# A change to a kernel

A Trainium2 kernel in raw Bass. Each change is traced through the code before it is run; then its result is given, and at the end why.

## The inputs

From the reference program:

~~~python
kernel_name = 'mk_dlrm_tower_d1_rec_r8_60d7e8'
~~~

The reference program's inputs, by name, type and shape:

~~~text
r_dense_features: float32 [512, 128]
ids: int32 [512, 26]
tbl_0: float32 [1000, 128]
tbl_1: float32 [125000, 128]
tbl_2: float32 [1250, 128]
tbl_3: float32 [12500, 128]
tbl_4: float32 [1000, 128]
tbl_5: float32 [1250, 128]
tbl_6: float32 [1250, 128]
tbl_7: float32 [12500, 128]
tbl_8: float32 [1000, 128]
tbl_9: float32 [1000, 128]
tbl_10: float32 [1000, 128]
tbl_11: float32 [1000, 128]
tbl_12: float32 [1250, 128]
tbl_13: float32 [1000, 128]
tbl_14: float32 [1000, 128]
tbl_15: float32 [12500, 128]
tbl_16: float32 [12500, 128]
tbl_17: float32 [1250, 128]
tbl_18: float32 [1000, 128]
tbl_19: float32 [1250, 128]
tbl_20: float32 [1250, 128]
tbl_21: float32 [12500, 128]
tbl_22: float32 [1250, 128]
tbl_23: float32 [12500, 128]
tbl_24: float32 [1000, 128]
tbl_25: float32 [1250, 128]
W_top1: float32 [607, 512]
b_top1: float32 [512]
W_top2: float32 [512, 256]
b_top2: float32 [256]
W_top3: float32 [256, 1]
~~~

## The kernel

This version passes the check below.

~~~python
from contextlib import ExitStack
import numpy as np
import concourse.bass as bass
from concourse import mybir
P = 128
BATCH = 512
D = 128
TABLES = 26
ROWS = [1000, 125000, 1250, 12500, 1000, 1250, 1250, 12500, 1000, 1000, 1000, 1000, 1250,
        1000, 1000, 12500, 12500, 1250, 1000, 1250, 1250, 12500, 1250, 12500, 1000, 1250]
FEATURES = TABLES + 1
HIDDEN1, HIDDEN2 = 512, 256
UNIT_BLOCKS1, UNIT_BLOCKS2 = HIDDEN1 // P, HIDDEN2 // P
HALF_BLOCKS1 = UNIT_BLOCKS1 // 2
SHORT = min(ROWS)
ONE_HOT = [f for f in range(TABLES) if ROWS[f] == SHORT][:9]
GATHERED = [f for f in range(TABLES) if f not in ONE_HOT]
ROW_PARTS = 125
CHUNKS = SHORT // ROW_PARTS
NQ, NG = len(ONE_HOT), len(GATHERED)
TILE = P
TILES = BATCH // TILE
SLOTS = FEATURES
FEATURE_OF_SLOT = [0] + [f + 1 for f in ONE_HOT] + [f + 1 for f in GATHERED]
SAMPLES_AT_ONCE = 4
QUADRANT = P // SAMPLES_AT_ONCE
GROUPS = TILE // SAMPLES_AT_ONCE
HALF_GROUPS = GROUPS // 2
JLOW = 3
JQ = SLOTS // JLOW
KEPT = [JLOW * (jq + 1) - 1 for jq in range(JQ)]
PAIR_AT = [sum(KEPT[:jq]) for jq in range(JQ)]
PAIR_ROWS = sum(KEPT)
GATHERS_PER_BANK = 4
GATHER_LOTS = [list(range(k, min(k + GATHERS_PER_BANK, NG))) for k in range(0, NG, GATHERS_PER_BANK)]
LOTS = len(GATHER_LOTS)
FILL_BANKS = 3
WARM_PRODUCTS = 13
RAW_RING, SPLIT_RING, ONE_HOT_RING, IDS_RING = 3, 2, 2, 3
C_IDENT, C_BASE, C_B1, C_B2, C_W3 = 0, P, P + 1, P + 5, P + 7
C_END = C_W3 + 2
def pair_rows():
    rows = np.full((PAIR_ROWS, JLOW), -1)
    for jq in range(JQ):
        for jj in range(JLOW):
            j = JLOW * jq + jj
            for i in range(j):
                a, b = sorted((FEATURE_OF_SLOT[i], FEATURE_OF_SLOT[j]))
                rows[PAIR_AT[jq] + i, jj] = D + a * (FEATURES - 1) - a * (a - 1) // 2 + b - a - 1
    return rows
def stages():
    def fills(t, lots):
        return [("gather", t, lot) for lot in lots]
    lots = range(LOTS)
    order = []
    early = fills(0, lots)
    for q in range(NQ):
        order.append(("one_hot", q))
        if q >= 1 and early:
            order.append(early.pop(0))
    order += early + fills(1, lots[:2])
    order += [("gram", 0, 0), ("gram", 0, 1), *fills(1, lots[2:]), *fills(2, lots[:2]), ("turn", 0),
              ("gram", 1, 0), ("layer1", 0, 0), ("gram", 1, 1), ("layer1", 0, 1), *fills(2, lots[2:3]),
              ("turn", 1), ("layer2", 0, 0), *fills(2, lots[3:]), ("layer2", 0, 1),
              ("gram", 2, 0), ("layer3", 0), ("layer1", 1, 0), ("gram", 2, 1), ("layer1", 1, 1), *fills(3, lots[:1]),
              ("turn", 2), ("layer2", 1, 0), *fills(3, lots[1:2]), ("layer2", 1, 1), *fills(3, lots[2:3]),
              ("layer3", 1), ("layer1", 2, 0), ("layer1", 2, 1), *fills(3, lots[3:]),
              ("gram", 3, 0), ("gram", 3, 1), ("layer2", 2, 0), ("layer2", 2, 1), ("turn", 3), ("layer3", 2),
              ("layer1", 3, 0), ("layer1", 3, 1), ("layer2", 3, 0), ("layer2", 3, 1), ("layer3", 3)]
    return order
STAGES = stages()
FILLS = [s for s in STAGES if s[0] in ("one_hot", "gather")]
def fills_with(q):
    return FILLS.index(("one_hot", q)) + 1
def copier(k):
    at = STAGES.index(FILLS[k])
    before = [s[0] for s in STAGES[:at] if s[0] in ("gram", "turn")]
    return "dve" if before and before[-1] == "turn" and k % 2 else "act"
def copies_until(engine, last):
    return sum(copier(k) == engine for k in range(last + 1))
def before_in_bank(k):
    return k - FILL_BANKS if k >= FILL_BANKS else None
def last_fill_of(tile):
    return max(k for k, f in enumerate(FILLS) if f[0] == "one_hot" or f[1] == tile)
def dlrm_tower(nc, ids_gather, ids_one_hot, dense_t, tables, w_pairs, w_dense, w2, small, out):
    f32, f32r, i32 = mybir.dt.float32, mybir.dt.float32r, mybir.dt.int32
    ALU = mybir.AluOpType
    ACT = mybir.ActivationFunctionType
    with ExitStack() as ctx:
        def sb(name, shape, dtype=f32):
            return ctx.enter_context(nc.sbuf_tensor(name, shape, dtype))
        def bank(name):
            return ctx.enter_context(nc.psum_tensor(name, [P, 512], f32))
        def sem(name):
            return ctx.enter_context(nc.semaphore(name))
        gather_ids = sb("gather_ids", [P, TILES * NG], i32)
        gathered = sb("gathered", [P, TILES, NG, D])
        spread_ids = sb("spread_ids", [P, IDS_RING, BATCH], i32)
        shifted_ids = sb("shifted_ids", [P, SPLIT_RING, BATCH])
        table_raw = sb("table_raw", [P, RAW_RING, CHUNKS, D])
        table_hi = sb("table_hi", [P, SPLIT_RING, CHUNKS, D], f32r)
        table_lo = sb("table_lo", [P, SPLIT_RING, CHUNKS, D], f32r)
        one_hot = sb("one_hot", [P, ONE_HOT_RING, CHUNKS, BATCH], f32r)
        dense = sb("dense", [P, BATCH])
        columns = sb("columns", [P, BATCH, SLOTS])
        gram = sb("gram", [P, SLOTS, QUADRANT])
        packed = sb("packed", [P, JLOW, PAIR_ROWS])
        pairs = sb("pairs", [PAIR_ROWS, JLOW, TILE])
        w_pairs_sb = sb("w_pairs_sb", [PAIR_ROWS, JLOW, HIDDEN1])
        w_dense_parts = sb("w_dense_parts", [P, 2, HIDDEN1])
        w_dense_sum = sb("w_dense_sum", [P, HIDDEN1])
        w2_sb = sb("w2_sb", [P, UNIT_BLOCKS1, HIDDEN2])
        hidden1 = sb("hidden1", [P, UNIT_BLOCKS1, TILE])
        hidden2 = sb("hidden2", [P, UNIT_BLOCKS2, TILE])
        consts = sb("consts", [P, C_END])
        warm = sb("warm", [P, BATCH], mybir.dt.bfloat16)
        warm_out = sb("warm_out", [P, 1])
        y = sb("y", [P, TILES])
        ident = consts[:, C_IDENT:C_IDENT + P]
        fill_bank = [bank(f"fill_bank{b}") for b in range(FILL_BANKS)]
        gram_banks = ctx.enter_context(nc.psum_tensor("gram_banks", [P, 2, 512], f32))
        pairs_bank = bank("pairs_bank")
        layer_bank = [bank("layer_bank0"), bank("layer_bank1")]
        gather_ids_in = sem("gather_ids_in")
        consts_in = sem("consts_in")
        dense_in = sem("dense_in")
        spread_ids_in = [sem(f"spread_ids_in{r}") for r in range(IDS_RING)]
        table_in = [sem(f"table_in{r}") for r in range(RAW_RING)]
        rows_in = [[sem(f"rows_in{t}_{lot}") for lot in range(LOTS)] for t in range(TILES)]
        w_pairs_in = sem("w_pairs_in")
        w_dense_in = sem("w_dense_in")
        w2_in = sem("w2_in")
        warm_ready = sem("warm_ready")
        shifted_ready = sem("shifted_ready")
        hi_ready = sem("hi_ready")
        lo_ready = sem("lo_ready")
        one_hot_ready = sem("one_hot_ready")
        fill_done = sem("fill_done")
        copied = {"act": sem("copied_by_act"), "dve": sem("copied_by_dve")}
        dense_slot_ready = sem("dense_slot_ready")
        gram_pads_ready = sem("gram_pads_ready")
        gram_done = sem("gram_done")
        gram_turned = sem("gram_turned")
        pairs_packed = sem("pairs_packed")
        pairs_done = sem("pairs_done")
        pairs_copied = sem("pairs_copied")
        w_dense_ready = sem("w_dense_ready")
        layer1_done = sem("layer1_done")
        hidden1_ready = [sem("hidden1_ready0"), sem("hidden1_ready1")]
        layer2_done = sem("layer2_done")
        hidden2_ready = [sem("hidden2_ready0"), sem("hidden2_ready1")]
        layer3_done = sem("layer3_done")
        y_ready = sem("y_ready")
        out_written = sem("out_written")
        block = ctx.enter_context(nc.Block())
        @block.sync
        def _(sp):
            def load_table(q):
                table = tables[ONE_HOT[q]].rearrange("(p c) d -> p (c d)", c=CHUNKS)
                even = ROW_PARTS // 16 * 16
                dst = table_raw[:, q % RAW_RING].rearrange("p c d -> p (c d)")
                if q >= RAW_RING:
                    sp.wait_ge(lo_ready, q - RAW_RING + 1)
                sp.dma_start(dst[0:even, :], table[0:even, :]).then_inc(table_in[q % RAW_RING], 16)
                sp.dma_start(dst[even:ROW_PARTS, :],
                             table[even:ROW_PARTS, :]).then_inc(table_in[q % RAW_RING], 16)
            def load_spread_ids(q):
                if q >= IDS_RING:
                    sp.wait_ge(shifted_ready, q - IDS_RING + 1)
                sp.dma_start(spread_ids[:, q % IDS_RING, :], ids_one_hot[q:q + 1, :].partition_broadcast(P)
                             ).then_inc(spread_ids_in[q % IDS_RING], 16)
            sp.dma_start(gather_ids[:], ids_gather).then_inc(gather_ids_in, 16)
            for q in range(NQ):
                load_spread_ids(q)
                if q == 0:
                    sp.dma_start(consts[:], small).then_inc(consts_in, 16)
                load_table(q)
                if q == 1:
                    sp.dma_start(dense[:], dense_t).then_inc(dense_in, 16)
                if q == 3:
                    sp.dma_start(w_dense_parts[:], w_dense).then_inc(w_dense_in, 16)
                if q == 4:
                    sp.dma_start(w_pairs_sb[:], w_pairs).then_inc(w_pairs_in, 16)
                    sp.dma_start(w2_sb[:], w2).then_inc(w2_in, 16)
            sp.wait_ge(y_ready, TILES)
            sp.dma_start(out, y[:]).then_inc(out_written, 16)
            sp.wait_ge(out_written, 16)
        @block.gpsimd
        def _(pool):
            pool.wait_ge(gather_ids_in, 16)
            for t in range(TILES):
                for lot, members in enumerate(GATHER_LOTS):
                    for k in members:
                        at = t * NG + k
                        pool.indirect_dma_start(
                            out=gathered[:, t, k, :], out_offset=None, in_=tables[GATHERED[k]],
                            in_offset=bass.IndirectOffsetOnAxis(ap=gather_ids[:, at:at + 1], axis=0),
                        ).then_inc(rows_in[t][lot], 16)
        def fill_copy(k):
            kind, *of = FILLS[k]
            if kind == "one_hot":
                return columns[:, :, 1 + of[0]], fill_bank[k % FILL_BANKS][:, :]
            t, lot = of
            members = GATHER_LOTS[lot]
            slot = 1 + NQ + members[0]
            src = fill_bank[k % FILL_BANKS][:, 0:len(members) * TILE].rearrange("p (f n) -> p n f", n=TILE)
            return columns[:, t * TILE:(t + 1) * TILE, slot:slot + len(members)], src
        @block.scalar
        def _(act):
            copy = nc.scalar.copy
            act.wait_ge(warm_ready, 1)
            nc.scalar.activation(warm_out[:], warm[:, 0:1], ACT.Identity)
            def shift(q):
                act.wait_ge(spread_ids_in[q % IDS_RING], 16 * (q // IDS_RING + 1))
                if q >= SPLIT_RING:
                    act.wait_ge(one_hot_ready, CHUNKS * (q - SPLIT_RING + 1))
                nc.scalar.activation(shifted_ids[0:ROW_PARTS, q % SPLIT_RING],
                                     spread_ids[0:ROW_PARTS, q % IDS_RING], ACT.Identity,
                                     bias=consts[0:ROW_PARTS, C_BASE:C_BASE + 1]).then_inc(shifted_ready, 1)
            def split_hi(q):
                act.wait_ge(table_in[q % RAW_RING], 32 * (q // RAW_RING + 1))
                if q >= SPLIT_RING:
                    act.wait_ge(fill_done, fills_with(q - SPLIT_RING))
                copy(table_hi[0:ROW_PARTS, q % SPLIT_RING],
                     table_raw[0:ROW_PARTS, q % RAW_RING]).then_inc(hi_ready, 1)
            act.wait_ge(consts_in, 16)
            for q in range(2):
                shift(q)
                split_hi(q)
            act.wait_ge(dense_in, 16)
            copy(columns[:, :, 0], dense[:]).then_inc(dense_slot_ready, 1)
            for stage, *of in STAGES:
                if stage in ("one_hot", "gather"):
                    k = FILLS.index((stage, *of))
                    ahead = of[0] + 2 if stage == "one_hot" and of[0] + 2 < NQ else None
                    if ahead is not None:
                        shift(ahead)
                    if copier(k) == "act":
                        act.wait_ge(fill_done, k + 1)
                        copy(*fill_copy(k)).then_inc(copied["act"], 1)
                    if ahead is not None:
                        split_hi(ahead)
                elif stage == "turn":
                    act.wait_ge(pairs_done, of[0] + 1)
                    copy(pairs[:].rearrange("c j n -> c (j n)"),
                         pairs_bank[0:PAIR_ROWS, 0:JLOW * TILE]).then_inc(pairs_copied, 1)
                elif stage == "layer1" and of[1] == 0:
                    act.wait_ge(layer1_done, 2 * of[0] + 1)
                    for m in range(HALF_BLOCKS1):
                        last = nc.scalar.activation(
                            hidden1[:, m, :], layer_bank[0][:, m * TILE:(m + 1) * TILE], ACT.Relu,
                            bias=consts[:, C_B1 + m:C_B1 + m + 1])
                    last.then_inc(hidden1_ready[0], 1)
                elif stage == "layer2" and of[1] == 0:
                    act.wait_ge(layer2_done, 2 * of[0] + 1)
                    nc.scalar.activation(hidden2[:, 0, :], layer_bank[0][:, 0:TILE], ACT.Relu,
                                         bias=consts[:, C_B2:C_B2 + 1]).then_inc(hidden2_ready[0], 1)
                elif stage == "layer3":
                    act.wait_ge(layer3_done, of[0] + 1)
                    copy(y[:, of[0]:of[0] + 1], layer_bank[1][:, 0:1]).then_inc(y_ready, 1)
        @block.vector
        def _(dve):
            copy = nc.vector.tensor_copy
            nc.vector.memset(warm[:], 0.0).then_inc(warm_ready, 1)
            nc.vector.memset(gram_banks[:], 0.0).then_inc(gram_pads_ready, 1)
            for q in range(NQ):
                dve.wait_ge(shifted_ready, q + 1)
                if q >= ONE_HOT_RING:
                    dve.wait_ge(fill_done, fills_with(q - ONE_HOT_RING))
                for c in range(CHUNKS):
                    nc.vector.tensor_scalar(
                        one_hot[0:ROW_PARTS, q % ONE_HOT_RING, c, :], shifted_ids[0:ROW_PARTS, q % SPLIT_RING],
                        float(c), None, ALU.is_equal).then_inc(one_hot_ready, 1)
                dve.wait_ge(hi_ready, q + 1)
                nc.vector.tensor_tensor(
                    table_lo[0:ROW_PARTS, q % SPLIT_RING], table_raw[0:ROW_PARTS, q % RAW_RING],
                    table_hi[0:ROW_PARTS, q % SPLIT_RING].bitcast(f32), ALU.subtract).then_inc(lo_ready, 1)
            dve.wait_ge(consts_in, 16)
            dve.wait_ge(w_dense_in, 16)
            nc.vector.tensor_tensor(w_dense_sum[:], w_dense_parts[:, 0, :], w_dense_parts[:, 1, :],
                                    ALU.add).then_inc(w_dense_ready, 1)
            for stage, *of in STAGES:
                if stage in ("one_hot", "gather"):
                    k = FILLS.index((stage, *of))
                    if copier(k) == "dve":
                        dve.wait_ge(fill_done, k + 1)
                        copy(*fill_copy(k)).then_inc(copied["dve"], 1)
                elif stage == "gram" and of[1] == 1:
                    dve.wait_ge(gram_done, 2 * of[0] + 2)
                    nc.vector.transpose(
                        gram[:], gram_banks[:, :, 0:HALF_GROUPS * SLOTS].rearrange(
                            "p h (g j) -> p j h g", j=SLOTS)).then_inc(gram_turned, 1)
                    dve.wait_ge(gram_turned, of[0] + 1)
                    for jq in range(JQ):
                        last = copy(packed[:, :, PAIR_AT[jq]:PAIR_AT[jq] + KEPT[jq]],
                                    gram[:, JLOW * jq:JLOW * (jq + 1), 0:KEPT[jq]])
                    last.then_inc(pairs_packed, 1)
                elif stage == "layer1" and of[1] == 1:
                    dve.wait_ge(layer1_done, 2 * of[0] + 2)
                    for m in range(HALF_BLOCKS1):
                        at = HALF_BLOCKS1 + m
                        last = nc.vector.tensor_scalar(
                            hidden1[:, at, :], layer_bank[1][:, m * TILE:(m + 1) * TILE],
                            consts[:, C_B1 + at:C_B1 + at + 1], 0.0, ALU.add, ALU.max)
                    last.then_inc(hidden1_ready[1], 1)
                elif stage == "layer2" and of[1] == 1:
                    dve.wait_ge(layer2_done, 2 * of[0] + 2)
                    nc.vector.tensor_scalar(hidden2[:, 1, :], layer_bank[1][:, 0:TILE],
                                            consts[:, C_B2 + 1:C_B2 + 2], 0.0, ALU.add,
                                            ALU.max).then_inc(hidden2_ready[1], 1)
        @block.tensor
        def _(pe):
            def bank_free(k):
                n = before_in_bank(k)
                if n is not None:
                    pe.wait_ge(copied[copier(n)], copies_until(copier(n), n))
            def multiply_table(k, q):
                bank_free(k)
                pe.wait_ge(hi_ready, q + 1)
                for c in range(CHUNKS):
                    pe.wait_ge(one_hot_ready, q * CHUNKS + c + 1)
                    nc.tensor.matmul(fill_bank[k % FILL_BANKS][:], table_hi[0:ROW_PARTS, q % SPLIT_RING, c, :],
                                     one_hot[0:ROW_PARTS, q % ONE_HOT_RING, c, :],
                                     start=(c == 0), stop=False)
                pe.wait_ge(lo_ready, q + 1)
                for c in range(CHUNKS):
                    last = nc.tensor.matmul(fill_bank[k % FILL_BANKS][:], table_lo[0:ROW_PARTS, q % SPLIT_RING, c, :],
                                            one_hot[0:ROW_PARTS, q % ONE_HOT_RING, c, :],
                                            start=False, stop=(c == CHUNKS - 1))
                last.then_inc(fill_done, 1)
            def turn_rows(k, t, lot):
                bank_free(k)
                members = GATHER_LOTS[lot]
                if t == 0 and lot == 0:
                    pe.wait_ge(consts_in, 16)
                pe.wait_ge(rows_in[t][lot], 16 * len(members))
                for n, f in enumerate(members):
                    last = nc.tensor.transpose(fill_bank[k % FILL_BANKS][:, n * TILE:(n + 1) * TILE],
                                               gathered[:, t, f, :], ident)
                last.then_inc(fill_done, 1)
            def dot_products(t, half):
                if t == 0 and half == 0:
                    pe.wait_ge(dense_slot_ready, 1)
                    pe.wait_ge(gram_pads_ready, 1)
                if half == 0:
                    for who in ("act", "dve"):
                        count = copies_until(who, last_fill_of(t))
                        if count:
                            pe.wait_ge(copied[who], count)
                if t and half == 0:
                    pe.wait_ge(gram_turned, t)
                for g in range(HALF_GROUPS):
                    for s in range(SAMPLES_AT_ONCE):
                        n = t * TILE + s * GROUPS + half * HALF_GROUPS + g
                        last = nc.tensor.matmul(
                            gram_banks[s * QUADRANT:s * QUADRANT + SLOTS, half, g * SLOTS:(g + 1) * SLOTS],
                            columns[:, n, :], columns[:, n, :], start=True, stop=True)
                last.then_inc(gram_done, 1)
            def turn_pairs(t):
                pe.wait_ge(pairs_packed, t + 1)
                if t:
                    pe.wait_ge(pairs_copied, t)
                for jj in range(JLOW):
                    last = nc.tensor.transpose(pairs_bank[0:PAIR_ROWS, jj * TILE:(jj + 1) * TILE],
                                               packed[:, jj, :], ident)
                last.then_inc(pairs_done, 1)
            def layer1(t, half):
                if half == 0 and t == 0:
                    pe.wait_ge(w_dense_ready, 1)
                    pe.wait_ge(w_pairs_in, 16)
                if t:
                    pe.wait_ge(hidden2_ready[half], t)
                    if half == 1:
                        pe.wait_ge(y_ready, t)
                for m in range(HALF_BLOCKS1):
                    units = slice((half * HALF_BLOCKS1 + m) * P, (half * HALF_BLOCKS1 + m + 1) * P)
                    sums = layer_bank[half][:, m * TILE:(m + 1) * TILE]
                    nc.tensor.matmul(sums, w_dense_sum[:, units], dense[:, t * TILE:(t + 1) * TILE],
                                     start=True, stop=False)
                    if half == 0 and m == 0:
                        pe.wait_ge(pairs_copied, t + 1)
                    for jj in range(JLOW):
                        last = nc.tensor.matmul(sums, w_pairs_sb[:, jj, units], pairs[:, jj, :],
                                                start=False, stop=(jj == JLOW - 1))
                last.then_inc(layer1_done, 1)
            def layer2(t, half):
                if t == 0 and half == 0:
                    pe.wait_ge(w2_in, 16)
                for k in range(UNIT_BLOCKS1):
                    if half == 0 and k % HALF_BLOCKS1 == 0:
                        pe.wait_ge(hidden1_ready[k // HALF_BLOCKS1], t + 1)
                    last = nc.tensor.matmul(layer_bank[half][:, 0:TILE],
                                            w2_sb[:, k, half * P:(half + 1) * P], hidden1[:, k, :],
                                            start=(k == 0), stop=(k == UNIT_BLOCKS1 - 1))
                last.then_inc(layer2_done, 1)
            def layer3(t):
                for half in range(2):
                    pe.wait_ge(hidden2_ready[half], t + 1)
                for k in range(UNIT_BLOCKS2):
                    last = nc.tensor.matmul(layer_bank[1][:, 0:1], hidden2[:, k, :],
                                            consts[:, C_W3 + k:C_W3 + k + 1],
                                            start=(k == 0), stop=(k == UNIT_BLOCKS2 - 1))
                last.then_inc(layer3_done, 1)
            pe.wait_ge(warm_ready, 1)
            for _ in range(WARM_PRODUCTS):
                nc.tensor.matmul(pairs_bank[:], warm[:, 0:P], warm[:], start=True, stop=True)
            for stage, *of in STAGES:
                if stage == "one_hot":
                    multiply_table(FILLS.index((stage, *of)), *of)
                elif stage == "gather":
                    turn_rows(FILLS.index((stage, *of)), *of)
                elif stage == "gram":
                    dot_products(*of)
                elif stage == "turn":
                    turn_pairs(*of)
                elif stage == "layer1":
                    layer1(*of)
                elif stage == "layer2":
                    layer2(*of)
                elif stage == "layer3":
                    layer3(*of)
def kernel(**inputs):
    import concourse.bacc as bacc
    from concourse.bass_utils import run_bass_kernel_spmd
    x = {name: np.ascontiguousarray(a) for name, a in inputs.items()}
    ids = x["ids"]
    w1 = x["W_top1"]
    padded = np.concatenate([w1, np.zeros((1, HIDDEN1), w1.dtype)])
    small = np.zeros((P, C_END), np.float32)
    small[:, C_IDENT:C_IDENT + P] = np.eye(P, dtype=np.float32)
    small[:, C_BASE] = np.arange(P) * -CHUNKS
    small[:, C_B1:C_B2] = x["b_top1"].reshape(-1, P).T
    small[:, C_B2:C_W3] = x["b_top2"].reshape(-1, P).T
    small[:, C_W3:C_END] = x["W_top3"].reshape(-1, P).T
    arrays = {
        "ids_gather": ids[:, GATHERED].reshape(TILES, TILE, NG).transpose(1, 0, 2).reshape(P, TILES * NG),
        "ids_one_hot": ids[:, ONE_HOT].T,
        "dense_t": x["r_dense_features"].T,
        "w_pairs": padded[pair_rows()],
        "w_dense": np.stack([w1[0:D], w1[-D:]], axis=1),
        "w2": x["W_top2"].reshape(UNIT_BLOCKS1, P, HIDDEN2).transpose(1, 0, 2),
        "small": small,
    }
    arrays |= {f"tbl_{f}": x[f"tbl_{f}"] for f in range(TABLES)}
    arrays = {name: np.ascontiguousarray(a) for name, a in arrays.items()}
    nc = bacc.Bacc("TRN2", target_bir_lowering=False, num_devices=1)
    d = {name: nc.dram_tensor(name, a.shape, mybir.dt.from_np(a.dtype), kind="ExternalInput").ap()
         for name, a in arrays.items()}
    out = nc.dram_tensor("out", (P, TILES), mybir.dt.float32, kind="ExternalOutput").ap()
    dlrm_tower(nc, d["ids_gather"], d["ids_one_hot"], d["dense_t"],
               [d[f"tbl_{f}"] for f in range(TABLES)], d["w_pairs"], d["w_dense"], d["w2"], d["small"], out)
    r = run_bass_kernel_spmd(nc, [arrays], core_ids=[0])
    return np.ascontiguousarray(r.results[0]["out"].T).reshape(BATCH, 1)
~~~

## The check

Each version is built for the chip and then run in the instruction-level simulator with its race detector on. The run must end, and the outputs must be finite and agree with the reference within bounds. A version can fail by a data race, a semaphore race, a deadlock, NaN or inf, wrong values, a read of memory that it has not written, or a refusal by the build. The simulator fills memory that was never written with NaN and refuses most reads of bytes that still belong to an earlier tile.

## Change 1, to the kernel above

~~~diff
--- before.py
+++ after.py
@@ -35,6 +35,7 @@
 GATHER_LOTS = [list(range(k, min(k + GATHERS_PER_BANK, NG))) for k in range(0, NG, GATHERS_PER_BANK)]
 LOTS = len(GATHER_LOTS)
 FILL_BANKS = 3
+OUTPUTS_AT = HALF_BLOCKS1 * TILE
 WARM_PRODUCTS = 13
 RAW_RING, SPLIT_RING, ONE_HOT_RING, IDS_RING = 3, 2, 2, 3
 C_IDENT, C_BASE, C_B1, C_B2, C_W3 = 0, P, P + 1, P + 5, P + 7
@@ -58,15 +59,17 @@
         order.append(("one_hot", q))
         if q >= 1 and early:
             order.append(early.pop(0))
+    def layer1(t, *blocks):
+        return [("layer1", t, m) for m in blocks]
     order += early + fills(1, lots[:2])
     order += [("gram", 0, 0), ("gram", 0, 1), *fills(1, lots[2:]), *fills(2, lots[:2]), ("turn", 0),
-              ("gram", 1, 0), ("layer1", 0, 0), ("gram", 1, 1), ("layer1", 0, 1), *fills(2, lots[2:3]),
+              ("gram", 1, 0), *layer1(0, 0, 1), ("gram", 1, 1), *layer1(0, 2, 3), *fills(2, lots[2:3]),
               ("turn", 1), ("layer2", 0, 0), *fills(2, lots[3:]), ("layer2", 0, 1),
-              ("gram", 2, 0), ("layer3", 0), ("layer1", 1, 0), ("gram", 2, 1), ("layer1", 1, 1), *fills(3, lots[:1]),
+              ("gram", 2, 0), ("layer3", 0), *layer1(1, 0, 1), ("gram", 2, 1), *layer1(1, 2, 3), *fills(3, lots[:1]),
               ("turn", 2), ("layer2", 1, 0), *fills(3, lots[1:2]), ("layer2", 1, 1), *fills(3, lots[2:3]),
-              ("layer3", 1), ("layer1", 2, 0), ("layer1", 2, 1), *fills(3, lots[3:]),
+              *layer1(2, 0, 1), ("layer3", 1), *layer1(2, 2), *fills(3, lots[3:4]), *layer1(2, 3), *fills(3, lots[4:]),
               ("gram", 3, 0), ("gram", 3, 1), ("layer2", 2, 0), ("layer2", 2, 1), ("turn", 3), ("layer3", 2),
-              ("layer1", 3, 0), ("layer1", 3, 1), ("layer2", 3, 0), ("layer2", 3, 1), ("layer3", 3)]
+              *layer1(3, 0, 1, 2, 3), ("layer2_both", 3), ("layer3", 3)]
     return order
 STAGES = stages()
 FILLS = [s for s in STAGES if s[0] in ("one_hot", "gather")]
@@ -121,6 +124,17 @@
         gram_banks = ctx.enter_context(nc.psum_tensor("gram_banks", [P, 2, 512], f32))
         pairs_bank = bank("pairs_bank")
         layer_bank = [bank("layer_bank0"), bank("layer_bank1")]
+        def layer1_sums(t, m):
+            half, at = divmod(m, HALF_BLOCKS1)
+            if t == TILES - 1:
+                return (layer_bank[half] if at == 0 else fill_bank[half])[:, 0:TILE]
+            return layer_bank[half][:, at * TILE:(at + 1) * TILE]
+        def layer2_sums(t, half):
+            if t == TILES - 1:
+                return [fill_bank[2][:, 0:TILE], gram_banks[:, 0, 0:TILE]][half]
+            return layer_bank[half][:, 0:TILE]
+        def sums_complete(t, m):
+            return UNIT_BLOCKS1 * t + (m if t == TILES - 1 else m // HALF_BLOCKS1 * HALF_BLOCKS1 + 1) + 1
         gather_ids_in = sem("gather_ids_in")
         consts_in = sem("consts_in")
         dense_in = sem("dense_in")
@@ -182,7 +196,7 @@
                 if q == 4:
                     sp.dma_start(w_pairs_sb[:], w_pairs).then_inc(w_pairs_in, 16)
                     sp.dma_start(w2_sb[:], w2).then_inc(w2_in, 16)
-            sp.wait_ge(y_ready, TILES)
+            sp.wait_ge(y_ready, 1)
             sp.dma_start(out, y[:]).then_inc(out_written, 16)
             sp.wait_ge(out_written, 16)
         @block.gpsimd
@@ -244,20 +258,17 @@
                     act.wait_ge(pairs_done, of[0] + 1)
                     copy(pairs[:].rearrange("c j n -> c (j n)"),
                          pairs_bank[0:PAIR_ROWS, 0:JLOW * TILE]).then_inc(pairs_copied, 1)
-                elif stage == "layer1" and of[1] == 0:
-                    act.wait_ge(layer1_done, 2 * of[0] + 1)
-                    for m in range(HALF_BLOCKS1):
-                        last = nc.scalar.activation(
-                            hidden1[:, m, :], layer_bank[0][:, m * TILE:(m + 1) * TILE], ACT.Relu,
-                            bias=consts[:, C_B1 + m:C_B1 + m + 1])
-                    last.then_inc(hidden1_ready[0], 1)
-                elif stage == "layer2" and of[1] == 0:
+                elif stage == "layer1" and of[1] < HALF_BLOCKS1:
+                    t, m = of
+                    act.wait_ge(layer1_done, sums_complete(t, m))
+                    nc.scalar.activation(hidden1[:, m, :], layer1_sums(t, m), ACT.Relu,
+                                         bias=consts[:, C_B1 + m:C_B1 + m + 1]).then_inc(hidden1_ready[0], 1)
+                elif stage == "layer2_both" or stage == "layer2" and of[1] == 0:
                     act.wait_ge(layer2_done, 2 * of[0] + 1)
-                    nc.scalar.activation(hidden2[:, 0, :], layer_bank[0][:, 0:TILE], ACT.Relu,
+                    nc.scalar.activation(hidden2[:, 0, :], layer2_sums(of[0], 0), ACT.Relu,
                                          bias=consts[:, C_B2:C_B2 + 1]).then_inc(hidden2_ready[0], 1)
-                elif stage == "layer3":
-                    act.wait_ge(layer3_done, of[0] + 1)
-                    copy(y[:, of[0]:of[0] + 1], layer_bank[1][:, 0:1]).then_inc(y_ready, 1)
+            act.wait_ge(layer3_done, TILES)
+            copy(y[:], layer_bank[1][:, OUTPUTS_AT:OUTPUTS_AT + TILES]).then_inc(y_ready, 1)
         @block.vector
         def _(dve):
             copy = nc.vector.tensor_copy
@@ -295,17 +306,15 @@
                         last = copy(packed[:, :, PAIR_AT[jq]:PAIR_AT[jq] + KEPT[jq]],
                                     gram[:, JLOW * jq:JLOW * (jq + 1), 0:KEPT[jq]])
                     last.then_inc(pairs_packed, 1)
-                elif stage == "layer1" and of[1] == 1:
-                    dve.wait_ge(layer1_done, 2 * of[0] + 2)
-                    for m in range(HALF_BLOCKS1):
-                        at = HALF_BLOCKS1 + m
-                        last = nc.vector.tensor_scalar(
-                            hidden1[:, at, :], layer_bank[1][:, m * TILE:(m + 1) * TILE],
-                            consts[:, C_B1 + at:C_B1 + at + 1], 0.0, ALU.add, ALU.max)
-                    last.then_inc(hidden1_ready[1], 1)
-                elif stage == "layer2" and of[1] == 1:
+                elif stage == "layer1" and of[1] >= HALF_BLOCKS1:
+                    t, m = of
+                    dve.wait_ge(layer1_done, sums_complete(t, m))
+                    nc.vector.tensor_scalar(
+                        hidden1[:, m, :], layer1_sums(t, m),
+                        consts[:, C_B1 + m:C_B1 + m + 1], 0.0, ALU.add, ALU.max).then_inc(hidden1_ready[1], 1)
+                elif stage == "layer2_both" or stage == "layer2" and of[1] == 1:
                     dve.wait_ge(layer2_done, 2 * of[0] + 2)
-                    nc.vector.tensor_scalar(hidden2[:, 1, :], layer_bank[1][:, 0:TILE],
+                    nc.vector.tensor_scalar(hidden2[:, 1, :], layer2_sums(of[0], 1),
                                             consts[:, C_B2 + 1:C_B2 + 2], 0.0, ALU.add,
                                             ALU.max).then_inc(hidden2_ready[1], 1)
         @block.tensor
@@ -364,40 +373,38 @@
                     last = nc.tensor.transpose(pairs_bank[0:PAIR_ROWS, jj * TILE:(jj + 1) * TILE],
                                                packed[:, jj, :], ident)
                 last.then_inc(pairs_done, 1)
-            def layer1(t, half):
-                if half == 0 and t == 0:
+            def layer1(t, m):
+                half, at = divmod(m, HALF_BLOCKS1)
+                if m == 0 and t == 0:
                     pe.wait_ge(w_dense_ready, 1)
                     pe.wait_ge(w_pairs_in, 16)
-                if t:
+                if at == 0 and t:
                     pe.wait_ge(hidden2_ready[half], t)
-                    if half == 1:
-                        pe.wait_ge(y_ready, t)
-                for m in range(HALF_BLOCKS1):
-                    units = slice((half * HALF_BLOCKS1 + m) * P, (half * HALF_BLOCKS1 + m + 1) * P)
-                    sums = layer_bank[half][:, m * TILE:(m + 1) * TILE]
-                    nc.tensor.matmul(sums, w_dense_sum[:, units], dense[:, t * TILE:(t + 1) * TILE],
-                                     start=True, stop=False)
-                    if half == 0 and m == 0:
-                        pe.wait_ge(pairs_copied, t + 1)
-                    for jj in range(JLOW):
-                        last = nc.tensor.matmul(sums, w_pairs_sb[:, jj, units], pairs[:, jj, :],
-                                                start=False, stop=(jj == JLOW - 1))
+                units = slice(m * P, (m + 1) * P)
+                sums = layer1_sums(t, m)
+                nc.tensor.matmul(sums, w_dense_sum[:, units], dense[:, t * TILE:(t + 1) * TILE],
+                                 start=True, stop=False)
+                if m == 0:
+                    pe.wait_ge(pairs_copied, t + 1)
+                for jj in range(JLOW):
+                    last = nc.tensor.matmul(sums, w_pairs_sb[:, jj, units], pairs[:, jj, :],
+                                            start=False, stop=(jj == JLOW - 1))
                 last.then_inc(layer1_done, 1)
-            def layer2(t, half):
-                if t == 0 and half == 0:
+            def layer2(t, halves):
+                if t == 0 and halves[0] == 0:
                     pe.wait_ge(w2_in, 16)
                 for k in range(UNIT_BLOCKS1):
-                    if half == 0 and k % HALF_BLOCKS1 == 0:
-                        pe.wait_ge(hidden1_ready[k // HALF_BLOCKS1], t + 1)
-                    last = nc.tensor.matmul(layer_bank[half][:, 0:TILE],
-                                            w2_sb[:, k, half * P:(half + 1) * P], hidden1[:, k, :],
-                                            start=(k == 0), stop=(k == UNIT_BLOCKS1 - 1))
-                last.then_inc(layer2_done, 1)
+                    if halves[0] == 0:
+                        pe.wait_ge(hidden1_ready[k // HALF_BLOCKS1], HALF_BLOCKS1 * t + k % HALF_BLOCKS1 + 1)
+                    for half in halves:
+                        product = nc.tensor.matmul(layer2_sums(t, half), w2_sb[:, k, half * P:(half + 1) * P],
+                                                   hidden1[:, k, :], start=(k == 0), stop=(k == UNIT_BLOCKS1 - 1))
+                        if k == UNIT_BLOCKS1 - 1:
+                            product.then_inc(layer2_done, 1)
             def layer3(t):
-                for half in range(2):
-                    pe.wait_ge(hidden2_ready[half], t + 1)
                 for k in range(UNIT_BLOCKS2):
-                    last = nc.tensor.matmul(layer_bank[1][:, 0:1], hidden2[:, k, :],
+                    pe.wait_ge(hidden2_ready[k], t + 1)
+                    last = nc.tensor.matmul(layer_bank[1][:, OUTPUTS_AT + t:OUTPUTS_AT + t + 1], hidden2[:, k, :],
                                             consts[:, C_W3 + k:C_W3 + k + 1],
                                             start=(k == 0), stop=(k == UNIT_BLOCKS2 - 1))
                 last.then_inc(layer3_done, 1)
@@ -416,7 +423,9 @@
                 elif stage == "layer1":
                     layer1(*of)
                 elif stage == "layer2":
-                    layer2(*of)
+                    layer2(of[0], of[1:])
+                elif stage == "layer2_both":
+                    layer2(of[0], (0, 1))
                 elif stage == "layer3":
                     layer3(*of)
 def kernel(**inputs):
~~~

### Trace

1. The hunks, in order.
- `OUTPUTS_AT = HALF_BLOCKS1 * TILE` = 2·128 = 256.
- `stages()`: layer1 becomes four stages per tile (m = 0..3); ("layer3", 1) moves between layer1(2,1) and layer1(2,2); tile 3 gets `layer2_both`.
- `layer1_sums`, `layer2_sums`, `sums_complete`: tile 3 uses layer_bank[0], fill_bank[0], layer_bank[1], fill_bank[1] for layer1, and fill_bank[2], gram_banks[:,0] for layer2.
- SP waits `y_ready` ≥ 1.
- ACT: one ReLU per block m = 0,1; one final copy of y from layer_bank[1][:, 256:260].
- DVE: one ReLU per block m = 2,3.
- PE: layer1 per block, `y_ready` wait removed; layer2 takes halves; layer3 writes column 256+t of layer_bank[1].
- Dispatch of `layer2_both`.

2. Counts. `layer1_done` rises once per block, 4 per tile. `sums_complete(t, m)` for t<3 is 4t+2 for m = 0,1 and 4t+4 for m = 2,3: t=0 gives 2,2,4,4; t=2 gives 10,10,12,12. For t=3 it is 13,14,15,16, one block each. `hidden1_ready[h]` rises twice per tile; layer2 waits 2t + k%2 + 1: t=0 gives 1,2 / 1,2; t=3 gives 7,8 / 7,8, reached exactly. `layer2_done`: two per tile, 7 and 8 from `layer2_both` at k=3; ACT waits 2·3+1 = 7, DVE 8. Each semaphore has one incrementing engine. Matmuls complete in program order, as the Trainium skill's TensorE: Matmul & The Clock Gate states, so each count has one meaning.

3. Fills. ROWS has ten 1000s, NQ = 9, NG = 17, LOTS = 5. FILLS: k 0..13 one-hots and tile 0, 14..18 tile 1, 19..23 tile 2, 24..28 tile 3. Copiers: k=22,23 follow turn 1, so 22 act, 23 dve; k=24 follows gram(2,1), act; k=25..28 follow turn 2, so 25 dve, 26 act, 27 dve, 28 act.

4. Deadlock? ACT at layer1(t,0) waits 4t+2; PE runs (t,0),(t,1) adjacent, needing `hidden2_ready[0]` ≥ t and `pairs_copied` ≥ t+1, both earlier in ACT's order. DVE at layer1(2,2) waits 12, which needs PE past gather(3,3) (k=27) and layer1(2,3). k=27 needs `bank_free`: copy of k=24, on ACT, earlier. DVE's copy of k=27 comes after, with `fill_done` ≥ 28 already met. k=28 needs copy 25 on DVE, ahead of layer1(2,2). No cycle forms.

5. Tile 3 banks. fill_bank[0] last held k=27, fill_bank[1] k=28, fill_bank[2] k=26. `dot_products(3,0)` waits `copied[who]` up to `last_fill_of(3)` = 28, ahead of layer1(3,·) on PE, so all three are free. gram_banks[:,0]: `turn_pairs(3)` waits `pairs_packed` ≥ 4, and those copies follow `dve.wait_ge(gram_turned, 4)`, which closes the transpose's read. layer1(3,0) waits `hidden2_ready[0]` ≥ 3, layer1(3,2) `hidden2_ready[1]` ≥ 3. With four distinct banks the per-block waits 13..16 never overlap a PE write to the bank being read. The two layer2 groups interleave in different banks, so each `start=(k == 0)` clears only its own.

6. New resident: columns 256..259 of layer_bank[1]. By the Trainium skill's PSUM — Partial Sum Buffer, a `first_mm` clears bits, not data, so earlier results survive later groups; each layer3 group (k=0,1) is contiguous on PE. Every column is written before `act.wait_ge(layer3_done, TILES)`, and `y_ready` ≥ 1 follows that copy. Values hold. The question is bank sharing: that page states that a PE write and a VectorE read in one bank × quadrant collide even at disjoint columns. Is DVE reading layer_bank[1] during any layer3?

7. layer3 by tile. `pe.wait_ge(hidden2_ready[k], t + 1)` now sits inside the k loop. The k=0 matmul into layer_bank[1][:, 256+t] waits only on `hidden2_ready[0]` (ACT). DVE's read `layer2_sums(of[0], 1)` = layer_bank[1][:, 0:128] for t<3 is signalled by `hidden2_ready[1]`, which is waited only before k=1. The old code waited on both halves first. What else lies between layer2(t,1) and layer3(t) on PE?
- t=0: gram(2,0). It waits copies up to `last_fill_of(2)` = 23 (DVE copy 23 precedes DVE's layer2(0,1) stage) and `gram_turned` ≥ 2 (gram(1,1), earlier still). Neither orders DVE's hidden2 ReLU. The k=0 matmul writes all 128 partitions of layer_bank[1] with nothing ordering it against that read.
- t=1: gather k=26 (`bank_free` on copy 23), layer1(2,0),(2,1) (ACT waits only). DVE's layer2(1,1) read stays unordered against layer3(1) k=0.
- t=2: turn(3) waits `pairs_packed` ≥ 4, from gram(3,1), which DVE runs before layer2(2,1). Unordered again, and only three transposes separate them in time.
- t=3: layer2 half 1 sits in gram_banks; bank 1's last read is DVE's m=2 ReLU, covered by `hidden1_ready[1]` ≥ 7. Closed.

8. Does ACT supply the order transitively? `hidden2_ready[0]` ≥ t+1 comes from ACT's layer2(t,0), which waits `layer2_done` ≥ 2t+1, before half 1 is even computed. ACT never waits on a DVE semaphore after the prologue. The pair in step 7 stands: PE write at bytes 1024+4t, DVE read of bytes 0..511, same bank, same quadrants. The bytes are disjoint, so it is a bank conflict, not an overlap of addresses. How the detector scopes PSUM accesses, the Trainium skill does not say; the check lists bank conflicts among races, and `start=True` also touches the whole bank's bits.

9. Remaining places. Removed `pe.wait_ge(y_ready, t)`: ACT no longer reads bank 1 mid-run, so nothing goes with it. layer1(t,2) rewriting bank 1 waits `hidden2_ready[1]` ≥ t. layer2(t,0) into layer_bank[0] at k=0 waits `hidden1_ready[0]` ≥ 2t+1 only, where the old wait covered both ReLUs. ACT's second ReLU reads layer_bank[0][:, 128:256] and signals 2t+2, waited at k=1. For t=0: between layer1(0,1) and layer2(0,0) the stages that wait on ACT are gather k=21 (`bank_free` copy 18, ACT, earlier) and turn(1) (`pairs_copied` ≥ 1, earlier). So the k=0 matmul with `start=True` into layer_bank[0][:, 0:128] is unordered against ACT's read of columns 128..255: the same kind of conflict, and earlier in program order than step 7. layer2(t,1) follows the k=3 wait 2t+2 on DVE. Closed there.

10. SBUF hazards. hidden1 rewrite at tile t+1: ACT waits 4(t+1)+2, after layer2(t,1) on PE; closed. hidden2[:,0] rewrite: ACT waits `layer2_done` 2t+3, whose matmul follows layer3(t) for t=0,1,2 in stage order; closed. Operands stay fp32, PSUM read by ACT and DVE only; space is unchanged.

11. Weighing. No deadlock, count error or unwritten read turns up. Two unordered same-bank pairs exist on the printed lines: layer2(0,0) k=0 against ACT's second ReLU in layer_bank[0], met first, then layer3(t) k=0 against DVE's ReLU in layer_bank[1]. The missing order is certain; whether it is flagged depends on bank-level detection, since the columns are disjoint. A PSUM bank conflict is the expected first failure.

Verdict before the run: it fails with a data race (chance of passing: 17 in 100).

### Result

The version failed with a data race.

~~~text
PsumBankConflict: PSUM bank conflict (core 0): PE WRITE(layer_bank0) and the earlier Activation READ(layer_bank0) both use PSUM bank 6, partitions 0-31, and nothing orders them: the earlier instruction is Activation instruction #44 and engine PE is only synchronized with Activation instructions through #43.
Prior Instruction I-411 : ACT Activation wait:S[layer1_done]>=2 out=[dt.float32@hidden1_set+128:[[512, 128], [1, 128]]] in=[dt.float32@layer_bank0_set+128:[[512, 128], [1, 128]], dt.float32@consts_set+130:[[137, 128], [1, 1]], 1, 0] func=ActivationFunctionType.Relu  update:S[hidden1_ready0]++1
Current Instruction I-1261 :  PE Matmult wait:S[hidden1_ready0]>=1 out=[dt.float32@layer_bank0_set:[[512, 128], [1, 128]]] in=[dt.float32@hidden1_set:[[512, 128], [1, 128]], dt.float32@w2_sb_set:[[1024, 128], [1, 128]]] start_tensor_calc=True stop_tensor_calc=False tile_size=(128, 128) tile_position=(0, 0) 
~~~

## Trying a fix

Step 9 found this: Activation #44, tile 0's second ReLU of `layer_bank0`, is unordered before PE's `hidden1_ready0` ≥ 1 matmul in bank 6. The first write needs count 2t+2. Step 7's `layer3` pair lacks the same order; tile 3 uses separate banks and keeps its finer waits.

~~~diff
--- before.py
+++ after.py
@@ -396,5 +396,6 @@
                 for k in range(UNIT_BLOCKS1):
                     if halves[0] == 0:
-                        pe.wait_ge(hidden1_ready[k // HALF_BLOCKS1], HALF_BLOCKS1 * t + k % HALF_BLOCKS1 + 1)
+                        ready = k % HALF_BLOCKS1 + 1 if t == TILES - 1 else HALF_BLOCKS1
+                        pe.wait_ge(hidden1_ready[k // HALF_BLOCKS1], HALF_BLOCKS1 * t + ready)
                     for half in halves:
                         product = nc.tensor.matmul(layer2_sums(t, half), w2_sb[:, k, half * P:(half + 1) * P],
@@ -403,4 +404,6 @@
                             product.then_inc(layer2_done, 1)
             def layer3(t):
+                if t < TILES - 1:
+                    pe.wait_ge(hidden2_ready[1], t + 1)
                 for k in range(UNIT_BLOCKS2):
                     pe.wait_ge(hidden2_ready[k], t + 1)
~~~

For tiles 0 to 2 the first `layer2` write now waits for both ACT ReLUs, counts 2, 4 and 6, and `layer3` waits for DVE's last read of `layer_bank[1]`. Both producers depend only on earlier PE stages, so no cycle forms. Tile 3 still reaches 7 and 8 in separate banks. The remaining risk is a conflict in the reused fill or gram banks, although the copy and `pairs_packed` waits appear to order them. Chance of passing: 91 in 100.

The patched version passed the check.

The run confirms that the patched version passes; it was not run on a chip. The patch cures the reported fault. The `layer3` hunk closes an unordered pair on the code's showing, but no run tested it alone. It gives up per-block starts for tiles 0 to 2, some needlessly: tile 2's first `layer2` write was already ordered by `dot_products(3, 0)`, and no bank conflict calls for both of DVE's ReLUs at k = 2, since that matmul writes `layer_bank[0]`. "tile 3 uses separate banks" fails for `layer3(3)`; the `hidden1_ready[1]` wait orders it.

## Why change 1 failed

The Trainium skill's PSUM — Partial Sum Buffer states the rule: two engines in one bank × quadrant collide even at disjoint columns, and colliding readers mostly get wrong data. A run on a chip meets the collision when the two instructions access that bank and quadrant at the same time. Before the change, one `last.then_inc(hidden1_ready[0], 1)` on the second ReLU protected both reads.

The trace in hindsight. The forecast was right. Step 9 decided it, and step 11 ranked that pair first. Some details are false or loose, and none changes a conclusion. Step 8 says that the check lists bank conflicts among races, but the printed check does not name them. Step 8 also says that ACT waits on no DVE semaphore after the prologue, yet `shift(ahead)` waits on `one_hot_ready` during the one-hot stages; these come before any `layer2`. Steps 4 and 10 give ACT's wait at layer1(t,0) as 4t+2, which step 10 writes as 4(t+1)+2 for the next tile, but for tile 3 `sums_complete` gives 13 for m = 0; no cycle follows from that, and the wait still follows layer2(2,1) on PE, so the hazard stays closed. Step 11 also names the first pair for tile 0 alone: layer2(1,0) lacked the order too, since copy 21 and `pairs_copied` ≥ 2 both precede tile 1's ReLUs on ACT.

The result settles the doubt in steps 8 and 11: the detector flags a shared bank and quadrant at disjoint columns. The second fault, from step 7, lies later in PE's program order and is not in the report.

To carry over. When one completion signal over several PSUM reads is split into a signal per block, check that the next matmul into that bank is ordered after every pending read in the quadrants that it writes, not only after the block whose data it consumes. Per-block waits are enough where no pending read uses those quadrants of the bank, or where another wait already gives the order.
